# A change to a kernel

A Trainium2 kernel in raw Bass. Each change is traced through the code before it is run; then its result is given, and at the end why.

## The inputs

The reference program's inputs, by name, type and shape:

~~~text
x: float32 [64, 64, 16, 16]
L0_conv_gamma1: float32 [64]
L0_conv_beta1: float32 [64]
L0_conv_w1: float32 [64, 64, 3, 3]
L0_conv_gamma2: float32 [64]
L0_conv_beta2: float32 [64]
L0_conv_w2: float32 [64, 64, 3, 3]
L0_conv_pat: int32 [3, 3]
L0_ffn_router_w: float32 [8, 64]
L0_ffn_w1: float32 [8, 682, 64]
L0_ffn_w2: float32 [8, 64, 682]
L0_ffn_w3: float32 [8, 682, 64]
~~~

## The kernel

This version passes the check below. Parts that the changes do not touch are left out, as marked.

~~~python
from contextlib import ExitStack
import concourse.bass as bass
from concourse import mybir
ALU = mybir.AluOpType
ACT = mybir.ActivationFunctionType
AX = mybir.AxisListType
F32 = mybir.dt.float32
F32R = mybir.dt.float32r
BF16 = mybir.dt.bfloat16
I32 = mybir.dt.int32
ROUND = 1.5 * 2.0 ** 23
LEVELS = 15.0
NOT_CHOSEN = -1e30
def conv_moe_kernel(nc, x, gamma1, beta1, w1, gamma2, beta2, w2, pat, router_w, ew1, ew2, ew3, out):
    N, C, H, W = x.shape
    E, HID, _ = ew1.shape
    HW = H * W
    HALF = N // 2
    S = 512
    IMG = S // HW
    NS = HALF * HW // S
    G = S // 128
    GH = 2 * G
    NP = NS // 2
    GP = 2 * GH
    TOK = N * HW
    TAPS = 9
    ROW = C + 2
    T = 512
    TH = T // 2
    REG = TOK + T
    DUMMY = E * REG
    SNAPS = tuple(range(4, NS + 1))
    FULL = [(2 * TOK * n // NS - E * (T - 1)) // T // 4 * 4 for n in SNAPS]
    ROWS_AHEAD, ROWS_PER_TILE = 100, 3.2
    NF = FULL[-1]
    NH = ((2 * TOK - NF * T) // TH + E - 1 + 1) // 2 * 2
    NT = NF + NH // 2
    NPAD = E * (TH // 128)
    HT = HID // 128
    HR = HID - HT * 128
    KT = HT + 1
    WST = (2 * HT + 1) * 128
    LV = len(SNAPS)
    TAIL3 = 64
    assert NS == 16 and C == 64 and E == 8 and KT == 6 and HR <= 64 and NT % 4 == 0
    xv = x.rearrange("(h p i) c a b -> h p c i (a b)", h=2, i=2 * IMG)
    outv = out.rearrange("(h p i) c a b -> h p c i (a b)", h=2, i=2 * IMG)
    xs = nc.dram_tensor("expert_rows", [E * REG + TH, ROW], F32).ap()
    yout = nc.dram_tensor("result_rows", [2 * TOK, C], F32).ap()
    wsc = nc.dram_tensor("expert_w13", [E * 128, WST], F32).ap()
    w2sc = nc.dram_tensor("expert_w2", [E * 128, KT * C], F32).ap()
    with ExitStack() as ctx:
        def sb(name, shape, dt=F32):
            return ctx.enter_context(nc.sbuf_tensor(name, shape, dt))
        def sem(name):
            return ctx.enter_context(nc.semaphore(name))
        bank = [ctx.enter_context(nc.psum_tensor(f"bank{i}", [128, 512], F32)) for i in range(8)]
        ident = sb("ident", [128, 128])
        same_half = sb("same_half", [128, 128])
        pair = sb("pair", [128, 128])
        half_col = sb("half_col", [128, 2])
        fold = sb("fold", [128, C])
        before = sb("before", [128, 128], BF16)
        ident_bf = sb("ident_bf", [128, 128], BF16)
        ones_bf = sb("ones_bf", [128, 128], BF16)
        centre = sb("centre_half", [128, 128])
        first_pref = sb("first_pref", [128, GP, E])
        expert_no = sb("expert_no", [128, LV, E])
        region = sb("region", [128, LV, E])
        tile_no = sb("tile_no", [128, 1])
        pad_off = sb("pad_off", [128, TH // 128, E])
        token0 = sb("token0", [128, GP])
        pad_rows = sb("pad_rows", [128, 2, ROW])
        silu_first = sb("silu_first", [128, 1])
        xb = sb("x_all", [128, NS * S])
        yb = sb("y_and_rows", [128, NS * GH * ROW])
        rows_all = yb[:, :].rearrange("p (s g r) -> p s g r", s=NS, g=GH)
        cb = sb("conv1_all", [128, NS * S])
        gb = sb("gamma_beta", [128, 4])
# ... lines 81 to 120 left out
        gate = sb("gates", [128, 2, NS, GH])
# ... lines 122 to 142 left out
        def carve(*shape):
            n = 1
            for d in shape:
                n *= d
            v = cb[:, free[0]:free[0] + n]
            free[0] += n
            assert free[0] <= NS * S
            if len(shape) == 1:
                return v
            names = "abc"[:len(shape)]
            return v.rearrange(f"p ({' '.join(names)}) -> p {' '.join(names)}",
                               **{names[i]: shape[i] for i in range(1, len(shape))})
# ... lines 155 to 164 left out
        yk = [[t[:, p * GP * C:(p + 1) * GP * C] for p in range(NP)] for t in (yb, cb)]
# ... lines 166 to 179 left out
        y_rdy = sem("y_ready")
        x_res = sem("x_plus_y_done")
        th_rdy = sem("tanh_ready")
        wm_rdy = sem("wmax_ready")
# ... lines 184 to 194 left out
        bva_rdy = sem("bn_var_ready")
        aff_rdy = sem("affine_ready")
        y_cen = sem("centred_copied")
        st_rdy = sem("norm_stats_ready")
# ... lines 199 to 224 left out
        ex_go = sem("exp_go")
        dummy_out = sem("dummy_out")
        map_rdy = sem("map_cols_ready")
        mapT_rdy = sem("map_turned")
        tmap_rdy = sem("tile_map_ready")
        padi_rdy = sem("pad_slots_ready")
        pad_out = sem("pad_out")
        xr_in = [[sem(f"{n}_rows_in{u}") for u in range(2)] for n in ("tile", "second")]
        wt_in = [[sem(f"{n}_w_in{u}") for u in range(2)] for n in ("tile", "second")]
        split_rdy = sem("split_ready")
        xt_rdy = sem("xT_ready")
        xt_sb = sem("xT_copied")
        h1_rdy = sem("h1_ready")
        h3_rdy = sem("h3_ready")
        silu_rdy = sem("silu_ready")
        mul_rdy = sem("hidden_ready")
        w2_rdy = sem("w2_done")
        y_sb = sem("y_copied")
        ro_rdy = sem("rows_out_ready")
        yr_sb = sem("y_rows_ready")
        y_out = [sem(f"y_scatter{v}") for v in range(4)]
        yk_in = [sem(f"results_in{p}") for p in range(NP)]
        gate_rdy = sem("gates_ready")
        g0_rdy = sem("gated_first_ready")
        g2_rdy = sem("gated_second_ready")
        g1_rdy = sem("gated_sum_ready")
        fin_rdy = sem("sum_turned")
        o_rdy = sem("out_ready")
        o_out = sem("out_stored")
        passed = sem("passed")
        def wait_apart(eng, sem_, value):
            eng.wait_ge(sem_, value)
            eng.sem_inc(passed, 1)
        def stripe(t, s):
            return t[:, bass.ds(s * S, S)]
        def pipelined(eng, front, back, n):
            front(0, 0)
            front(1, 1)
            back(0, 0)
            front(2, 0)
            back(1, 1)
            with eng.Fori(1, n // 2 - 1) as turn:
                i = 2 * turn
                front(i + 1, 1)
                back(i, 0)
                front(i + 2, 0)
                back(i + 1, 1)
            front(n - 1, 1)
            back(n - 2, 0)
            back(n - 1, 1)
        def pairs(eng, step):
            step(0, first=True)
            with eng.Fori(1, NP - 2) as p:
                step(p)
            step(NP - 2, last=2)
            step(NP - 1, last=1)
        def tiles(eng, tile):
            for v in range(4):
                tile(v, v, (0, 0, 0), first=v == 0)
            with eng.Fori(1, NF // 4 - 1) as four:
                for v in range(4):
                    tile(4 * four + v, v, (0, 0, 0))
            tile(NF - 4, 0, (0, 0, 0))
            tile(NF - 3, 1, (0, 0, 0))
            tile(NF - 2, 2, (0, 0, 1))
            tile(NF - 1, 3, (0, 1, 1))
            with eng.Fori(NF // 4, NT // 4 - 1) as four:
                for v in range(4):
                    tile(4 * four + v, v, (1, 1, 1))
# ... lines 294 to 301 left out
        def w_bank(b):
            return bank[6 + b % 2]
# ... lines 304 to 307 left out
        fin_ps = [bank[0:2], bank[2:4]]
        def gate_of(k, p):
            return gate[:, k, 2 * p:2 * p + 2, :].rearrange("p a g -> p (a g)").unsqueeze(2).broadcast_to([128, GP, C])
        NSMALL = 2 + 1 + 1
        block = ctx.enter_context(nc.Block())
        @block.sync
        def _(sp):
            for p in range(NP):
                if p >= 2:
                    sp.wait_ge(x_in[p % 2], 32 * (p // 2))
# ... lines 318 to 333 left out
            def weights_in(e):
                for k, w in enumerate((ew1, ew3)):
                    we = w.rearrange("e h c -> e (h c)")
                    sp.dma_start(wr[:, k, :, :].rearrange("p t c -> p (t c)"),
                                 we[bass.ds(e, 1), 0:HT * 128 * C].rearrange("a (p n) -> (a p) n", p=128)
                                 ).then_inc(w_in, 16)
                    sp.dma_start(wt[TAIL3 * k:TAIL3 * k + HR, :],
                                 we[bass.ds(e, 1), HT * 128 * C:HID * C].rearrange("a (p n) -> (a p) n", p=HR)
                                 ).then_inc(w_in, 16)
            def weights2_in(e):
                sp.dma_start(wr2[:], ew2[bass.ds(e, 1), :, :].rearrange("a c h -> (a c) h")).then_inc(w2_in, 16)
            def weights_out(e):
                sp.dma_start(wsc[bass.ds(e * 128, 128), :], wstk[:].bitcast(F32)).then_inc(w_out, 16)
                sp.dma_start(w2sc[bass.ds(e * 128, 128), :], w2s[:].rearrange("p k c -> p (k c)")).then_inc(w_out, 16)
# ... lines 348 to 360 left out
            def scattered(stripes):
                for u in range(2):
                    sp.wait_ge(scat[u], 16 * 2 * GH * ((stripes + 1 - u) // 2))
            def load_rows(j, u, two=0):
                sp.wait_ge(split_rdy, j + 1)
                n = T >> two
                for i in range(1 + two):
                    at = tmap[0:1, two, bass.ds(2 * j - 2 * NF + i if two else j, 1)]
                    src = sp.value_load(at, min_val=0, max_val=DUMMY if two else DUMMY - T)
                    sp.dma_start(xrow[u][:, 2 * i:2 * i + n // 128, :],
                                 xs[bass.ds(src, n), :].rearrange("(p g) c -> p g c", g=n // 128)
                                 ).then_inc(xr_in[i][u], 16)
            def load_weights(j, u, two=0, first=False):
                for i in range(1 + two):
                    at = tmap[0:1, 2 + two, bass.ds(2 * j - 2 * NF + i if two else j, 1)]
                    exp = sp.value_load(at, min_val=0, max_val=(E - 1) * 128)
                    if not first and i == 0:
                        sp.wait_ge(h1_rdy, KT * j - KT)
                    sp.dma_start(wbuf[i][u].bitcast(F32), wsc[bass.ds(exp, 128), :]).then_inc(wt_in[i][u], 16)
                    if not first and i == 0:
                        sp.wait_ge(w2_rdy, KT // 2 * j - KT // 2 + 2)
                    sp.dma_start(w2buf[i][u].rearrange("p k c -> p (k c)"), w2sc[bass.ds(exp, 128), :]
                                 ).then_inc(wt_in[i][u], 16)
            scattered(SNAPS[0])
            for u in range(2):
                load_rows(u, u)
                load_weights(u, u, first=True)
            for u in range(2):
                load_rows(2 + u, u)
            for j in range(2, NF - 2):
                load_weights(j, j % 2)
                if j + 2 in FULL:
# ... lines 393 to 396 left out
            for u in range(2):
                load_weights(NF - 2 + u, u)
                load_rows(NF + u, u, two=1)
            with sp.Fori(NF // 2, NT // 2 - 1) as pair_:
                j = 2 * pair_
                for u in range(2):
# ... lines 403 to 406 left out
            for v in range(4):
                sp.wait_ge(y_out[v], 64 * (NT // 4))
            for p in range(NP):
                for k in range(2):
                    sp.dma_start(yk[k][p].rearrange("q (i n) -> q i n", i=2),
                                 yout[p * 4 * S + k * TOK:(p + 1) * 4 * S + k * TOK, :]
                                 .rearrange("(i q g) c -> q i (g c)", i=2, g=GH)).then_inc(yk_in[p], 16)
            for p in range(NP):
                sp.wait_ge(o_rdy, 2 * p + 6)
                for h in range(2):
                    sp.dma_start(outv[h, p], xb[64 * h:64 * h + 64, 2 * S * p:2 * S * (p + 1)]
                                 .rearrange("c (i p) -> c i p", i=2 * IMG)).then_inc(o_out, 16)
            sp.wait_ge(o_out, 32 * NP)
        @block.gpsimd
        def _(pool):
            def made(ins, n=[0]):
                n[0] += 1
                ins.then_inc(p_step, 1)
                pool.wait_ge(p_step, n[0])
            made(nc.gpsimd.memset(ident[:], 0.0))
            made(nc.gpsimd.affine_select(out=ident[:], in_=ident[:], compare_op=ALU.not_equal, fill=1.0,
                                         base=0, pattern=[[-1, 128]], channel_multiplier=1))
            made(nc.gpsimd.tensor_copy(ident_bf[:], ident[:]))
            made(nc.gpsimd.memset(before[:], 1.0))
            made(nc.gpsimd.affine_select(out=before[:], in_=before[:], compare_op=ALU.is_gt, fill=0.0,
                                         base=0, pattern=[[1, 128]], channel_multiplier=-1))
            iota = lambda t, pattern, base, cm: made(nc.gpsimd.iota(t, pattern=pattern, base=base,
                   channel_multiplier=cm, allow_small_or_imprecise_dtypes=True))
            iota(first_pref[:], [[0, GP], [-1, E]], E, 0)
            iota(expert_no[:], [[0, LV], [1, E]], 0, 0)
            iota(region[:], [[0, LV], [1, E]], 0, 0)
            iota(tile_no[:], [[0, 1]], 0, 1)
            iota(pad_off[:], [[128, TH // 128], [0, E]], 0, 1)
            iota(token0[:], [[2 * S, 2], [1, GH]], 0, GH)
            made(nc.gpsimd.memset(ones_bf[:], 1.0))
            pool.sem_inc(const_p, 1)
            for t in (chosen, rwt, wblk, *qpad):
                ins = nc.gpsimd.memset(t[:], 0.0)
            ins.then_inc(zero_p, 1)
            pool.wait_ge(small_in, 16 * NSMALL)
            made(nc.gpsimd.tensor_copy(patf[:], pati[:]))
            pool.wait_ge(wq_rdy, 4)
            wv = wc[:].rearrange("o k (i t) -> o (k i) t", t=TAPS)
            nc.gpsimd.tensor_tensor(wv, wv, patf[:].unsqueeze(1).broadcast_to([C, 2 * C, TAPS]),
                                    ALU.mult).then_inc(wmask_rdy, 1)
            pool.wait_ge(aff_rdy, 1)
            with pool.Fori(0, NS) as s:
                nc.gpsimd.tensor_tensor(stripe(xb, s), stripe(xb, s), stripe(yb, s), ALU.add).then_inc(x_res, 1)
            def scatter_row(i):
                s, k, g = i // (2 * GH), i % (2 * GH) // GH, i % GH
                u = s % 2
                if i % (2 * GH) == 0:
                    wait_apart(pool, slot_rdy, s + 1)
                    if s >= 2:
                        wait_apart(pool, scat[u], (s - u) * 128)
                nc.gpsimd.indirect_dma_start(
                    xs, bass.IndirectOffsetOnAxis(ap=slot_all[:, s, k * GH + g:k * GH + g + 1], axis=0),
                    rows_all[:, s, g, :], None).then_inc(scat[u], 16)
            def scatter_y(j, v):
                wait_apart(pool, yr_sb, j + 3)
                for g in range(4):
                    nc.gpsimd.indirect_dma_start(
                        yout, bass.IndirectOffsetOnAxis(ap=destc[v][:, g:g + 1], axis=0),
                        yrow[v][:, g, :], None, bounds_check=2 * TOK - 1, oob_is_err=False
                    ).then_inc(y_out[v], 16)
            def scatter_pad(i):
                if i == 0:
                    wait_apart(pool, padi_rdy, 1)
                nc.gpsimd.indirect_dma_start(
                    xs, bass.IndirectOffsetOnAxis(ap=padi_flat[:, i:i + 1], axis=0),
                    pad_rows[:, 0, :], None).then_inc(pad_out, 16)
            padi_flat = padi[:].rearrange("p i e -> p (i e)")
            done, padded = 0, 0
            for j in range(NF - 2):
                upto = min(int(ROWS_AHEAD + ROWS_PER_TILE * j), 2 * GH * NS)
                while done < upto:
                    scatter_row(done)
# ... lines 484 to 489 left out
            assert done == 2 * GH * NS and padded == NPAD
            for j in range(NF - 2, NT):
                scatter_y(j, j % 4)
            pool.wait_ge(gate_rdy, 1)
            for p in range(NP):
                pool.wait_ge(yk_in[p], 32)
                y = yk[1][p].rearrange("p (g c) -> p g c", g=GP)
                nc.gpsimd.tensor_tensor(y, y, gate_of(1, p), ALU.mult).then_inc(g2_rdy, 1)
        @block.scalar
        def _(act):
# ... lines 500 to 504 left out
            def square(p):
                v = p % 2
                for u in range(2):
                    s = 2 * p + u
                    act.wait_ge(cen_rdy, s + 1)
                    if u == 0:
                        act.wait_ge(var_rdy, p)
                    nc.scalar.activation(sqs[v][:, u, :], cen_ps[v][u][:], ACT.Square).then_inc(sq_rdy, 1)
                    nc.scalar.activation(stripe(yb, s), cen_ps[v][u][:], ACT.Copy).then_inc(y_cen, 1)
            def sd(p):
                act.wait_ge(sd_rdy, 2 * p + 1)
                nc.scalar.activation(st[:, 1, :], st[:, 0, :], ACT.Sqrt).then_inc(sd_rdy, 1)
# ... lines 517 to 537 left out
            def blocks(k):
                act.wait_ge(wT_rdy, k + 1)
                turned = w_bf[k].rearrange("p (t c) -> p t c", t=TAPS)
                nc.scalar.activation(wblk[0:64, k, :, 0:64], turned[0:64], ACT.Copy)
                nc.scalar.activation(wblk[64:128, k, :, 64:128], turned[64:128], ACT.Copy).then_inc(wb_rdy, 1)
# ... lines 543 to 553 left out
            def affine(l, s, u):
                act.wait_ge(qp_rdy, s + l * NS + 1)
                nc.scalar.activation(qt[u][:], stripe(cb if l else yb, s), ACT.Relu,
                                     bias=aff[:, l, 1:2], scale=aff[:, l, 0:1]).then_inc(q_rdy, 1)
            def keep_conv1(s, u):
                act.wait_ge(cv_rdy, s + 3)
                nc.scalar.activation(stripe(cb, s), conv_ps[u][:], ACT.Copy).then_inc(c1_rdy, 1)
            act.wait_ge(bva_rdy, 1)
            nc.scalar.activation(bt[:, 0, 1:2], bt[:, 0, 0:1], ACT.Sqrt).then_inc(bsd_rdy, 1)
            act.wait_ge(aff_rdy, 1)
            pipelined(act, lambda s, u: affine(0, s, u), keep_conv1, NS)
            act.wait_ge(bva_rdy, 2)
            nc.scalar.activation(bt[:, 1, 1:2], bt[:, 1, 0:1], ACT.Sqrt).then_inc(bsd_rdy, 1)
            act.wait_ge(aff_rdy, 2)
            def squares(p):
                for u in range(2):
                    s = 2 * p + u
                    act.wait_ge(x1_rdy, s + 3)
                    nc.scalar.activation(stripe(xb, s), x1[u][:], ACT.Copy).then_inc(x1_kept, 1)
                for u in range(2):
                    act.wait_ge(rT_rdy, 2 * p + u + 1)
                    nc.scalar.activation(sq[:, u, :], rT_ps[u][:], ACT.Square).then_inc(rs_rdy, 1)
            def route(p, first=False, last=0):
                act.wait_ge(rsd_rdy, 2 * p + 1)
                nc.scalar.activation(st[:, 1, :], st[:, 0, :], ACT.Sqrt).then_inc(rsd_rdy, 1)
                if not last:
                    for u in range(2):
                        affine(1, 2 * p + 4 + u, u)
                if not first:
                    wait_apart(act, w_out, 32 * p)
                for b in range(3):
                    n = min(512, WST - 512 * b)
                    act.wait_ge(wt_ps, 4 * p + b + 1)
                    nc.scalar.activation(wstk[:, 512 * b:512 * b + n], w_bank(b)[:, 0:n],
# ... lines 588 to 603 left out
            def silu(j, k):
                m = 128 if k < HT else HR
                act.wait_ge(h1_rdy, KT * j + k + 1)
                nc.scalar.activation(sbuf[k % 3][0:m, :], h1_ps[k % 3][0:m, :], ACT.Silu).then_inc(silu_rdy, 1)
            def copy_xT(j, u):
                act.wait_ge(xt_rdy, j + 1)
                nc.scalar.activation(xT[0][u][:], turn_ps[:], ACT.Copy)
                nc.scalar.activation(xT[1][u][0:C, :], turn_ps[C:2 * C, :], ACT.Copy)
                nc.scalar.activation(xT[1][u][C:2 * C, :], turn_ps[0:C, :], ACT.Copy).then_inc(xt_sb, 1)
            def copy_y(j, u):
                act.wait_ge(w2_rdy, KT // 2 * j + KT // 2 + 2)
                act.wait_ge(ro_rdy, j + 1)
                nc.scalar.activation(ysb[u], y_ps[:], ACT.Copy).then_inc(y_sb, 1)
            def tile(j, v, two, first=False, last=0):
                u = v % 2
                if not first:
                    copy_y(j - 1, 1 - u)
                for k in range(KT):
                    silu(j, k)
                if last != 1:
                    copy_xT(j + 1, 1 - u)
            copy_xT(0, 0)
            tiles(act, tile)
            copy_y(NT - 1, 1)
            act.wait_ge(gate_rdy, 1)
            for p in range(NP):
                act.wait_ge(yk_in[p], 32)
                y = yk[0][p].rearrange("p (g c) -> p g c", g=GP)
                for g in range(GP):
                    ins = nc.scalar.activation(y[:, g, :], y[:, g, :], ACT.Copy,
                                               scale=gate[:, 0, 2 * p + g // GH, g % GH:g % GH + 1])
                ins.then_inc(g0_rdy, 1)
        @block.vector
        def _(dve):
            class Chain:
                base = 0
                def begin(self, n=0, per=0):
                    self.at, self.k, self.per = n, 0, per
                    return self
                def __call__(self, ins, *between):
                    self.k += 1
                    ins.then_inc(self.sem, 1)
                    for work in between:
                        work()
                    dve.wait_ge(self.sem, self.base + self.at * self.per + self.k)
                def end(self):
                    assert self.k == self.per, self.k
            def chain(name):
                c = Chain()
                c.sem = sem(name)
                return c
            V = nc.vector
            one = chain("vector_straight").begin()
            dve.sem_inc(o_rdy, 4)
            for s_ in (qp_rdy, x1_rdy, split_rdy, yr_sb):
                dve.sem_inc(s_, 2)
            dve.sem_inc(mul_rdy, 3)
            for s_ in (rn_rdy, ch_rdy, y_rdy):
                dve.sem_inc(s_, 1)
            V.memset(wt[:], 0.0)
            V.memset(w2s[:], 0.0).then_inc(w_zero, 1)
            V.memset(run[:], 0.0)
            one(V.memset(pad_rows[:], 0.0))
            one(V.memset(pad_rows[:, :, C:C + 1], float(1 << 20)))
            one(V.memset(same_half[:], 0.0))
            V.memset(same_half[0:64, 0:64], 1.0 / C)
# ... lines 670 to 676 left out
            for h in range(2):
                one(V.tensor_scalar(pair[:, C * h:C * h + C], fold[:], 0.5, None, ALU.mult))
            one(V.tensor_scalar(region[:], region[:], float(REG), None, ALU.mult))
            one(V.tensor_copy(base[:], region[:, 0, :]))
            V.tensor_copy(token[:], token0[:]).then_inc(const_v, 1)
            dve.wait_ge(th_rdy, 1)
            V.tensor_reduce(wmax[:], wc[:], AX.X, ALU.max, apply_absolute_value=True).then_inc(wm_rdy, 1)
            one(V.tensor_reduce(rwm[:], rw[:], AX.X, ALU.add))
            one(V.tensor_scalar(rwm[:], rwm[:], -1.0 / C, None, ALU.mult))
            V.tensor_scalar(rwc[:, 0, :], rw[:], rwm[:, 0:1], None, ALU.add)
            V.tensor_scalar(rwc[:, 1, :], rw[:], rwm[:, 0:1], None, ALU.add).then_inc(rr_rdy, 1)
            dve.wait_ge(wmt_rdy, 1)
            one(V.tensor_reduce(wmax_row[:], wmt_ps, AX.X, ALU.max))
            V.tensor_copy(wmax_spread[:], wmax_row[:].broadcast_to([2, C])).then_inc(wmr_rdy, 1)
            def rstd(c, *between):
                var, sd_, r, w = (st[:, k] for k in range(4))
                fill = [(f,) for f in between] + [()] * (4 - len(between))
                c(V.reciprocal(r, sd_), *fill[0])
                c(V.tensor_tensor(w, var, r, ALU.mult), *fill[1])
                c(V.tensor_tensor(w, w, r, ALU.mult), *fill[2])
                c(V.tensor_scalar(w, w, -0.5, 1.5, ALU.mult, ALU.add), *fill[3])
                c(V.tensor_tensor(r, r, w, ALU.mult))
            ln = chain("vector_layernorm")
            def variance(p):
                dve.wait_ge(var_rdy, p + 2)
                V.tensor_scalar(st[:, 0, :], var_ps[p % 2][:, 0:GP], 1e-6, None, ALU.add).then_inc(sd_rdy, 1)
            def spread(p):
                c = ln.begin(p, 5)
                dve.wait_ge(sd_rdy, 2 * p + 2)
                rstd(c)
                dve.wait_ge(bc_rdy, 2 * p + 2)
                V.tensor_copy(wide[:], st[:, 2, :].unsqueeze(2).broadcast_to([128, GP, C])).then_inc(rstd_rdy, 1)
                c.end()
            def norm(p, u):
                s = 2 * p + u
                dve.wait_ge(bc_rdy, s + 3)
                dve.wait_ge(y_cen, s + 1)
                V.tensor_tensor(stripe(yb, s), stripe(yb, s), bc_ps[u][:], ALU.mult).then_inc(y_rdy, 1)
            def stats0(p):
                for u in range(2):
                    s = 2 * p + u
                    dve.wait_ge(y_rdy, s + 2)
                    V.bn_stats(bn[:, 0, s, :], stripe(yb, s)).then_inc(st_rdy, 1)
            variance(0)
            dve.wait_ge(wma_rdy, 1)
            one(V.tensor_scalar(wrec[:], wma_ps, 2.0, None, ALU.mult))
            V.reciprocal(wrec[:], wrec[:]).then_inc(wrec_rdy, 1)
            spread(0)
            for p in range(1, NP):
                variance(p)
                norm(p - 1, 0)
                spread(p)
                norm(p - 1, 1)
                stats0(p - 1)
            norm(NP - 1, 0)
            norm(NP - 1, 1)
            stats0(NP - 1)
            dve.wait_ge(st_rdy, NS)
            V.memset(hbuf[HT], 0.0)
# ... lines 736 to 739 left out
            def batch_norm(l, of):
# ... lines 741 to 760 left out
                V.scalar_tensor_tensor(aff[:, l, 1:2], gb[:, 2 * l + 1:2 * l + 2], LEVELS, t[:, 3:4],
                                       ALU.mult, ALU.subtract).then_inc(aff_rdy, 1)
            q_chain = chain("vector_quant")
            def quant_round(l, s, u):
                dve.wait_ge(q_rdy, s + l * NS + 1)
                V.tensor_scalar(qt[u][:], qt[u][:], LEVELS, ROUND, ALU.min, ALU.add).then_inc(q_chain.sem, 1)
            def quant_pad(l, s, u):
                dve.wait_ge(q_chain.sem, s + l * NS + 1)
                dve.wait_ge(cv_rdy, s + l * NS + 1)
                V.tensor_scalar(qpad[u][:, :, 1:H + 1, 1:W + 1],
                                qt[u][:].rearrange("p (i a b) -> p i a b", i=IMG, a=H), -ROUND, None,
                                ALU.add).then_inc(qp_rdy, 1)
            def quantise(l, s, u):
                quant_round(l, s, u)
                quant_pad(l, s, u)
            b_chain = chain("vector_conv1_stats")
            def stats1(s, u):
                dve.wait_ge(c1_rdy, s + 3)
                c = b_chain.begin(s, 1)
                c(V.bn_stats(bn[:, 1, bass.ds(s, 1), :].rearrange("p a n -> p (a n)"), stripe(cb, s)))
                c.end()
            dve.wait_ge(gb_in, 16 * 8)
            batch_norm(0, 1.0)
            pipelined(dve, lambda s, u: quantise(0, s, u),
                      lambda s, u: None if isinstance(s, int) and s == 0 else stats1(s - 1, 1 - u), NS)
            stats1(NS - 1, 1)
            batch_norm(1, 1.0 / (LEVELS * LEVELS))
            r_chain = chain("vector_route")
            def add_conv(p, u):
                s = 2 * p + u
                dve.wait_ge(cv_rdy, s + NS + 3)
                dve.wait_ge(x_res, NS)
                dve.wait_ge(x1_kept, s + 1)
                dve.wait_ge(lg_rdy, p + 1)
                V.scalar_tensor_tensor(x1[u][:], conv_ps[u][:], 1.0 / (LEVELS * LEVELS), stripe(xb, s),
                                       ALU.mult, ALU.add).then_inc(x1_rdy, 1)
            def of_pair(t, p):
                v = t[:, bass.ds(2 * p, 2)]
                return v.rearrange("p a g e -> p (a g) e") if len(t.shape) == 4 else v.rearrange("p a g -> p (a g)")
            def route(p, first=False, last=0):
                c = r_chain.begin(p, 21)
                wideof = lambda a, n: a.unsqueeze(2).broadcast_to([128, a.shape[1], n])
                wr_ = wr[:].rearrange("p k t c -> p (k t) c")
                rows_p = of_pair(rows_all, p)
                lgs, m2 = of_pair(lg, p), of_pair(top2, p)
                def high():
                    dve.wait_ge(w_in, 64 * p + 64)
                    V.tensor_copy(wsp[:, 0:2 * HT, 0, :], wr_)
                    V.tensor_copy(wsp[:, 2 * HT, 0, :], wt[:]).then_inc(ws_rdy, 1)
                def low(n):
                    def work():
                        dve.wait_ge(ws_rdy, 2 * p + 1)
                        a = slice(4 * n, min(4 * n + 4, 2 * HT))
                        ins = V.tensor_tensor(wsp[:, a, 1, :], wr_[:, a], wsp[:, a, 0, :].bitcast(F32), ALU.subtract)
                        if 4 * n + 4 >= 2 * HT:
                            V.tensor_tensor(wsp[:, 2 * HT, 1, :], wt[:], wsp[:, 2 * HT, 0, :].bitcast(F32), ALU.subtract
                                            ).then_inc(ws_rdy, 1)
                    return work
                def norm_rows(u):
                    def work():
                        rows_s = rows_all[:, bass.ds(2 * p + u, 1)].rearrange("p a g r -> p (a g) r")
                        ins = V.tensor_tensor(rows_s[:, :, 0:C], rT_ps[u][:].rearrange("p (g c) -> p g c", c=C),
                                              wideof(st[:, 2, GH * u:GH * u + GH], C), ALU.mult)
                        if u == 1:
                            ins.then_inc(rn_rdy, 1)
                    return work
                next_conv = [lambda u=u: add_conv(p + 1, u) if last != 1 else None for u in range(2)]
                quant = [lambda f=f, u=u: f(1, 2 * p + 4 + u, u) if not last else None
                         for f in (quant_round, quant_pad) for u in range(2)]
                assert 2 * HT <= 12
                dve.wait_ge(rs_rdy, 2 * p + 2)
                c(V.tensor_reduce(st[:, 0], sq[:].rearrange("p u (g c) -> p (u g) c", c=C), AX.X, ALU.add))
                V.tensor_scalar(st[:, 0], st[:, 0], 1.0 / C, 1e-5, ALU.mult, ALU.add).then_inc(rsd_rdy, 1)
                high()
# ... lines 835 to 837 left out
                c(V.tensor_tensor(ra[:], lg_ps.rearrange("p (g e) -> p g e", e=E), wideof(st[:, 2], E), ALU.mult),
                  norm_rows(0))
                c(V.tensor_reduce(m1[:], ra[:], AX.X, ALU.max), norm_rows(1))
                c(V.tensor_tensor(lgs, ra[:], wideof(m1[:], E), ALU.subtract),
                  lambda: V.tensor_copy(rows_p[:, :, C], token[:]))
                c(V.scalar_tensor_tensor(rb[:], lgs, 0.0, first_pref[:], ALU.is_equal, ALU.mult), next_conv[0])
                c(V.tensor_reduce(mm[:], rb[:], AX.X, ALU.max), next_conv[1])
                c(V.tensor_tensor(oh[:, 0], rb[:], wideof(mm[:], E), ALU.is_equal),
                  lambda: V.tensor_copy(rows_p[:, :, C + 1], mm[:]))
                c(V.scalar_tensor_tensor(ra[:], oh[:, 0], NOT_CHOSEN, lgs, ALU.mult, ALU.add), quant[0])
                c(V.tensor_reduce(m2, ra[:], AX.X, ALU.max), quant[1])
                c(V.tensor_tensor(rb[:], ra[:], wideof(m2, E), ALU.is_equal),
                  lambda: V.tensor_scalar(token[:], token[:], float(4 * S), None, ALU.add))
                c(V.tensor_tensor(rb[:], rb[:], first_pref[:], ALU.mult))
                c(V.tensor_reduce(mm[:], rb[:], AX.X, ALU.max))
                c(V.tensor_tensor(oh[:, 1], rb[:], wideof(mm[:], E), ALU.is_equal))
                V.tensor_tensor(chosen[:, 0:GP, :], oh[:, 0], oh[:, 1], ALU.add).then_inc(ch_rdy, 1)
# ... lines 855 to 859 left out
                c(V.tensor_tensor(rk[:], oh[:], pos[:, 0:GP, :].unsqueeze(1).broadcast_to([128, 2, GP, E]), ALU.mult),
                  lambda: V.tensor_copy(base[:], pos[:, GP, :]),
                  lambda: V.tensor_copy(bases[:, bass.ds(2 * p, 2)], pos[:, GH:GP + 1:GH, :]))
                c(V.tensor_reduce(slot_f[:], rk[:], AX.X, ALU.add))
                V.tensor_copy(slot_all[:, bass.ds(2 * p, 2)].rearrange("p i (k g) -> p k i g", k=2),
                              slot_f[:].rearrange("p k (i g) -> p k i g", i=2)).then_inc(slot_rdy, 2)
# ... lines 866 to 873 left out
            V.memset(mm[:], 0.0).then_inc(ex_go, 1)
            tiles_of, begin, cnt, a, in_, tmp = (tm[:, k] for k in range(6))
            flat = lambda v: v.rearrange("p l e -> p (l e)")
            cum = tm[:, 6]
# ... lines 878 to 880 left out
            V.tensor_copy(padi[:], padf[:]).then_inc(padi_rdy, 1)
            one(V.tensor_scalar(tmp, cnt, -(T / 2 - 0.5), 1.0 / T, ALU.add, ALU.mult))
            one(V.tensor_scalar(cum, tmp, ROUND, -ROUND, ALU.add, ALU.add))
            V.memset(begin[:, 0, :], 0.0)
            one(V.tensor_copy(begin[:, 1:LV, :], cum[:, 0:LV - 1, :]))
            one(V.tensor_tensor(tiles_of, cum, begin, ALU.subtract))
            Z = LV * E
            def less_before(out_, of):
                n = of.shape[1]
                one(V.tensor_copy(run[:, 0, Z:Z + n], of))
                step, at = 1, 0
                while step < n:
                    one(V.tensor_tensor(run[:, 1 - at, Z:Z + n], run[:, at, Z:Z + n],
                                        run[:, at, Z - step:Z - step + n], ALU.add))
                    step, at = 2 * step, 1 - at
                one(V.tensor_tensor(out_, of, run[:, at, Z:Z + n], ALU.subtract))
            less_before(flat(tmp), flat(tiles_of))
            def place(a_, in_t, less_, n_of, start, rows_, reg, exps, col):
                one(V.tensor_scalar(a_, less_, tile_no[:, 0:1], None, ALU.add))
                one(V.tensor_tensor(in_t, a_, n_of, ALU.is_lt))
                one(V.scalar_tensor_tensor(in_t, a_, 0.0, in_t, ALU.is_ge, ALU.mult))
                one(V.scalar_tensor_tensor(a_, a_, float(rows_), start, ALU.mult, ALU.add))
                one(V.tensor_tensor(a_, a_, reg, ALU.add))
                one(V.tensor_tensor(a_, a_, in_t, ALU.mult))
                one(V.tensor_reduce(tcol[:, col:col + 1], a_, AX.X, ALU.add))
                if col:
                    one(V.tensor_reduce(tcol[:, 4:5], in_t, AX.X, ALU.add))
                one(V.tensor_tensor(in_t, in_t, exps, ALU.mult))
                one(V.tensor_reduce(tcol[:, 2 + col:3 + col], in_t, AX.X, ALU.add))
            one(V.tensor_scalar(begin, begin, float(T), None, ALU.mult))
            place(flat(a), flat(in_), flat(tmp), flat(tiles_of), flat(begin), T, flat(region[:]),
                  flat(expert_no[:]), 0)
            V.tensor_copy(twide[:, 0, :], tcol[:, 2:3].broadcast_to([128, 128])).then_inc(map_rdy, 1)
            dve.wait_ge(mapT_rdy, 1)
            V.tensor_scalar(expert_of[:, 0, :], bank[5][:, 128:256], -1.0, float(E), ALU.mult, ALU.add)
            V.tensor_copy(tmap[:, 0, :], bank[5][0:1, 0:128])
            V.tensor_scalar(tmap[:, 2, :], bank[5][0:1, 128:256], 128.0, None, ALU.mult).then_inc(tmap_rdy, 1)
            rest, first, nh, ah, inh, less = (th[:, k] for k in range(6))
            one(V.tensor_scalar(first, tmp[:, LV - 1, :], float(NF), 0.0, ALU.add, ALU.max))
            one(V.tensor_tensor(first, first, tiles_of[:, LV - 1, :], ALU.min))
            one(V.scalar_tensor_tensor(first, first, float(T), begin[:, LV - 1, :], ALU.mult, ALU.add))
            one(V.tensor_tensor(rest, cnt[:, LV - 1, :], first, ALU.subtract))
            one(V.tensor_scalar(nh, rest, TH / 2 - 0.5, 1.0 / TH, ALU.add, ALU.mult))
            one(V.tensor_scalar(nh, nh, ROUND, -ROUND, ALU.add, ALU.add))
            less_before(less, nh)
            place(ah, inh, less, nh, first, TH, region[:, 0, :], expert_no[:, 0, :], 1)
            one(V.tensor_scalar(tcol[:, 4:5], tcol[:, 4:5], -float(DUMMY), float(DUMMY), ALU.mult, ALU.add))
            V.tensor_tensor(tcol[:, 1:2], tcol[:, 1:2], tcol[:, 4:5], ALU.add)
            V.tensor_copy(twide[:, 1, :], tcol[:, 3:4].broadcast_to([128, 128])).then_inc(map_rdy, 1)
            dve.wait_ge(mapT_rdy, 2)
            V.tensor_scalar(expert_of[:, 1, :], bank[5][:, 384:512], -1.0, float(E), ALU.mult, ALU.add)
            V.tensor_copy(tmap[:, 1, :], bank[5][0:1, 256:384])
            V.tensor_scalar(tmap[:, 3, :], bank[5][0:1, 384:512], 128.0, None, ALU.mult).then_inc(tmap_rdy, 1)
            d_chain = chain("vector_split")
            def split(j, u, two=0):
                c = d_chain.begin(j, 2)
                dve.wait_ge(xr_in[0][u], (j - u) * 8 + 16)
                if two:
                    dve.wait_ge(xr_in[1][u], (j - NF - u) * 8 + 16)
                if not isinstance(j, int) or j >= 2:
                    dve.wait_ge(xt_rdy, j - 1)
                xr = xrow[u][:, :, 0:C]
                n = 4 >> two
                for i in range(1 + two):
                    at = bass.ds(2 * j - 2 * NF + i if two else j, 1)
                    ins = V.tensor_scalar(second[u][:, n * i:n * i + n], xrow[u][:, n * i:n * i + n, C + 1],
                                          expert_of[:, two, at], float(TOK), ALU.not_equal, ALU.mult)
                c(ins)
                V.tensor_tensor(dest_all[:, bass.ds(j, 1), :].rearrange("p a g -> p (a g)"), second[u][:],
# ... lines 950 to 953 left out
            def hidden(j, u, k):
                n = KT * j + k
                m = 128 if k < HT else HR
                dve.wait_ge(silu_rdy, n + 1)
                if k < HT:
                    dve.wait_ge(h3_rdy, HT * j + k + 1)
                    h3 = h3_ps[k % 3][:]
                else:
                    h3 = h1_ps[k % 3][TAIL3:TAIL3 + HR, :]
                dve.wait_ge(w2_rdy, KT // 2 * j + k // 2)
                V.tensor_tensor(hbuf[k][0:m, :], sbuf[k % 3][0:m, :], h3, ALU.mult).then_inc(mul_rdy, 1)
            def rows_out(j, v):
                dve.wait_ge(ro_rdy, j + 3)
                if not isinstance(j, int) or j >= 4:
                    dve.wait_ge(y_out[v], (j - v) * 16)
                V.tensor_reduce(yrow[v], turn_ps[:].rearrange("p (g h c) -> p g c h", g=4, h=2), AX.X, ALU.add)
                V.tensor_copy(destc[v][:], dest_all[:, bass.ds(j, 1), :].rearrange("p a g -> p (a g)")
                              ).then_inc(yr_sb, 1)
            def tile(j, v, two, first=False, last=0):
                u = v % 2
                for k in range(KT):
                    hidden(j, u, k)
                    if k == 1 and not first:
                        rows_out(j - 1, (v - 1) % 4)
                if not last:
                    split(j + 2, u, two[2])
            split(0, 0)
            split(1, 1)
            tiles(dve, tile)
            rows_out(NT - 1, 3)
            g0, g1 = gate[:, 0], gate[:, 1]
            dve.wait_ge(ex_rdy, 2)
            one(V.tensor_reduce(gsum[:], lg[:], AX.X, ALU.add))
            one(V.reciprocal(g0, gsum[:]))
            one(V.tensor_tensor(g1, top2[:], g0, ALU.mult))
            one(V.scalar_tensor_tensor(gsum[:], g0, 1e-9, g1, ALU.add, ALU.add))
            one(V.reciprocal(gsum[:], gsum[:]))
            for k in range(2):
                ins = V.tensor_tensor(gate[:, k], gate[:, k], gsum[:], ALU.mult)
            ins.then_inc(gate_rdy, 1)
            def add(p):
                for u in range(2):
                    s = 2 * p + u
                    dve.wait_ge(fin_rdy, s + 9)
                    V.tensor_tensor(stripe(xb, s), stripe(xb, s), fin_ps[p % 2][u][:], ALU.add).then_inc(o_rdy, 1)
            for p in range(NP):
                dve.wait_ge(g2_rdy, p + 1)
                dve.wait_ge(g0_rdy, p + 1)
                V.tensor_tensor(yk[0][p], yk[0][p], yk[1][p], ALU.add).then_inc(g1_rdy, 1)
                if p:
                    add(p - 1)
            add(NP - 1)
        @block.tensor
        def _(pe):
            mm = nc.tensor.matmul
            pe.sem_inc(fin_rdy, 8)
            for s_ in (bc_rdy, cv_rdy, w2_rdy, ro_rdy):
                pe.sem_inc(s_, 2)
            for s_ in (var_rdy, lg_rdy):
                pe.sem_inc(s_, 1)
            pe.wait_ge(const_p, 1)
            pe.wait_ge(const_v, 1)
            def centred(p):
                for u in range(2):
                    s = 2 * p + u
                    pe.wait_ge(x_in[p % 2], (p // 2) * 32 + 32)
                    if p >= 2:
                        pe.wait_ge(y_cen, s - 3)
                    mm(cen_ps[p % 2][u][:], centre[:], stripe(xb, s), start=True, stop=True).then_inc(cen_rdy, 1)
            def var(p):
                pe.wait_ge(sq_rdy, 2 * p + 2)
                for g in range(2 * G):
                    ins = mm(var_ps[p % 2][:, 2 * g:2 * g + 2],
                             sqs[p % 2].rearrange("p u n -> p (u n)")[:, 128 * g:128 * g + 128], half_col[:],
                             start=True, stop=True)
                ins.then_inc(var_rdy, 1)
            def spread(p):
                pe.wait_ge(rstd_rdy, p + 1)
                for u in range(2):
                    if p >= 1:
                        pe.wait_ge(y_rdy, 2 * p + u)
                    for g in range(G):
                        ins = nc.tensor.transpose(bc_ps[u][:, 128 * g:128 * g + 128],
                                                  wide[:].rearrange("p g c -> p (g c)")[:, S * u + 128 * g:S * u + 128 * g + 128],
                                                  ident[:])
                    ins.then_inc(bc_rdy, 1)
# ... lines 1040 to 1046 left out
            def turn_conv_weights(k):
                pe.wait_ge(wq_rdy, k + 5)
                for t in range(TAPS):
                    ins = nc.tensor.transpose(w_bf[k][:, C * t:C * t + C],
                                              wdup[:, k, t, :, :].rearrange("o d i -> o (d i)"), ident_bf[0:C, 0:C])
                ins.then_inc(wT_rdy, 1)
            for p in range(NP):
                if p + 2 < NP:
                    centred(p + 2)
                if p + 1 < NP:
                    var(p + 1)
                spread(p)
                if p >= NP - 2:
                    turn_conv_weights(p - NP + 2)
            pe.wait_ge(wb_rdy, 2)
            pe.wait_ge(rr_rdy, 1)
            nc.tensor.transpose(bank[7][:, 0:E], rwc[:].rearrange("e d c -> e (d c)"), ident[0:E, 0:E]).then_inc(rT2, 1)
            def pair_up(l):
                pe.wait_ge(agg_rdy, l + 1)
                mm(bank[6][:, 0:2], pair[:], mv2[:, l, :], start=True, stop=True).then_inc(pr_rdy, 1)
            def conv(l, s, u):
                pe.wait_ge(qp_rdy, s + l * NS + 3)
                if l == 0:
                    pe.wait_ge(c1_rdy, s + 1)
                else:
                    pe.wait_ge(x1_rdy, s + 1)
                for t in range(TAPS):
                    ky, kx = divmod(t, 3)
                    ins = mm(conv_ps[u][:], wblk[:, l, t, :], qpad[u][:, :, ky:ky + H, kx:kx + W],
                             start=t == 0, stop=t == TAPS - 1)
                ins.then_inc(cv_rdy, 1)
# ... lines 1078 to 1094 left out
            def conv_pair(p):
                for u in range(2):
                    conv(1, 2 * p + u, u)
            def stack_weights(p):
# ... lines 1099 to 1111 left out
                nc.tensor.transpose(w_bank(3)[0:HR, C * HT:C * KT], wr2[:, HT * 128:HID],
                                    ident[0:C, 0:C]).then_inc(wt_ps, 1)
            def route(p, first=False, last=0):
                stack_weights(p)
                if last != 1:
# ... lines 1117 to 1130 left out
            for i in range(2):
                pe.wait_ge(map_rdy, i + 1)
                mm(bank[5][0:1, 256 * i:256 * i + 128], tcol[:, i:i + 1], ident[:], start=True, stop=True)
                mm(bank[5][:, 256 * i + 128:256 * i + 256], twide[:, i, :], ident[:], start=True, stop=True
                   ).then_inc(mapT_rdy, 1)
            def turn(j, u, first=False):
                pe.wait_ge(split_rdy, j + 3)
                if not first:
                    pe.wait_ge(yr_sb, j + 1)
                for g in range(4):
                    ins = nc.tensor.transpose(turn_ps[:, 128 * g:128 * g + 128],
                                              hl[u][:, g, :, :].rearrange("p d c -> p (d c)"), ident[:])
                ins.then_inc(xt_rdy, 1)
            def up(j, u, k, two=0):
                n = KT * j + k
                if k == 0:
                    pe.wait_ge(wt_in[0][u], (j - u) * 16 + 32)
                    if two:
                        pe.wait_ge(wt_in[1][u], (j - NF - u) * 16 + 32)
                    pe.wait_ge(xt_sb, j + 1)
                pe.wait_ge(mul_rdy, n + 1)
# ... lines 1152 to 1162 left out
            def down(j, u, k, two=0):
                if k == 0:
                    pe.wait_ge(y_sb, j + 1)
                wait_apart(pe, mul_rdy, KT * j + k + 5)
                for e in range(1 + two):
                    rows_ = slice(TH * e, TH * e + (T >> two))
                    for i in range(k, k + 2):
                        h = 64 * (i % 2)
                        ins = mm(y_ps[h:h + 64, rows_], w2buf[e][u][:, i, :], hbuf[i][:, rows_],
                                 start=i < 2 and e == 0, stop=i >= KT - 2 and e == two)
                ins.then_inc(w2_rdy, 1)
            def rows_out(j, u, last=False):
                pe.wait_ge(y_sb, j + 2)
                if not last:
                    pe.wait_ge(xt_sb, j + 2)
                else:
                    pe.wait_ge(yr_sb, j + 2)
                for g in range(4):
                    ins = nc.tensor.transpose(turn_ps[:, 128 * g:128 * g + 128], ysb[u][:, 128 * g:128 * g + 128],
                                              ident[:])
                ins.then_inc(ro_rdy, 1)
            def tile(j, v, two, first=False, last=0):
                u = v % 2
                for k in range(KT):
                    up(j, u, k, two[0])
                    if k == 2 and not first:
                        rows_out(j - 1, 1 - u)
                if last != 1:
                    turn(j + 1, 1 - u, first)
                for k in range(0, KT, 2):
                    down(j, u, k, two[0])
# ... lines 1194 to 1204 left out
_INS = ['x', 'L0_conv_gamma1', 'L0_conv_beta1', 'L0_conv_w1', 'L0_conv_gamma2', 'L0_conv_beta2', 'L0_conv_w2',
        'L0_conv_pat', 'L0_ffn_router_w', 'L0_ffn_w1', 'L0_ffn_w2', 'L0_ffn_w3']
def kernel(**inputs):
# ... lines 1208 to 1213 left out
    for name in _INS:
        a = np.ascontiguousarray(inputs[name])
        arrays[f"in_{name}"] = a
        args.append(nc.dram_tensor(f"in_{name}", a.shape, mb.dt.from_np(a.dtype), kind="ExternalInput").ap())
    shape = inputs['x'].shape
    args.append(nc.dram_tensor("out_0", shape, mb.dt.from_np(np.dtype("float32")), kind="ExternalOutput").ap())
# ... lines 1220 to 1223 left out
~~~

## The check

Each version is built for the chip and then run in the instruction-level simulator with its race detector on. The run must end, and the outputs must be finite and agree with the reference within bounds. A version can fail by a data race, a semaphore race, a deadlock, NaN or inf, wrong values, a read of memory that it has not written, or a refusal by the build. The simulator fills memory that was never written with NaN and refuses most reads of bytes that still belong to an earlier tile.

## Change 1, to the kernel above

~~~diff
--- before.py
+++ after.py
@@ -43,6 +43,7 @@
     WST = (2 * HT + 1) * 128
     LV = len(SNAPS)
     TAIL3 = 64
+    ACT_GROUPS = 12
     assert NS == 16 and C == 64 and E == 8 and KT == 6 and HR <= 64 and NT % 4 == 0
     xv = x.rearrange("(h p i) c a b -> h p c i (a b)", h=2, i=2 * IMG)
     outv = out.rearrange("(h p i) c a b -> h p c i (a b)", h=2, i=2 * IMG)
@@ -246,6 +247,7 @@
         yk_in = [sem(f"results_in{p}") for p in range(NP)]
         gate_rdy = sem("gates_ready")
         g0_rdy = sem("gated_first_ready")
+        g0v_rdy = sem("gated_first_rest_ready")
         g2_rdy = sem("gated_second_ready")
         g1_rdy = sem("gated_sum_ready")
         fin_rdy = sem("sum_turned")
@@ -445,13 +447,17 @@
             ins.then_inc(zero_p, 1)
             pool.wait_ge(small_in, 16 * NSMALL)
             made(nc.gpsimd.tensor_copy(patf[:], pati[:]))
+            def residual(s):
+                pool.wait_ge(y_rdy, s + 2)
+                nc.gpsimd.dma_start(stripe(xb, s), stripe(yb, s), accum_op=ALU.add).then_inc(x_res, 16)
+            for s in range(4):
+                residual(s)
             pool.wait_ge(wq_rdy, 4)
             wv = wc[:].rearrange("o k (i t) -> o (k i) t", t=TAPS)
             nc.gpsimd.tensor_tensor(wv, wv, patf[:].unsqueeze(1).broadcast_to([C, 2 * C, TAPS]),
                                     ALU.mult).then_inc(wmask_rdy, 1)
-            pool.wait_ge(aff_rdy, 1)
-            with pool.Fori(0, NS) as s:
-                nc.gpsimd.tensor_tensor(stripe(xb, s), stripe(xb, s), stripe(yb, s), ALU.add).then_inc(x_res, 1)
+            for s in range(4, NS):
+                residual(s)
             def scatter_row(i):
                 s, k, g = i // (2 * GH), i % (2 * GH) // GH, i % GH
                 u = s % 2
@@ -629,7 +635,7 @@
             for p in range(NP):
                 act.wait_ge(yk_in[p], 32)
                 y = yk[0][p].rearrange("p (g c) -> p g c", g=GP)
-                for g in range(GP):
+                for g in range(ACT_GROUPS):
                     ins = nc.scalar.activation(y[:, g, :], y[:, g, :], ACT.Copy,
                                                scale=gate[:, 0, 2 * p + g // GH, g % GH:g % GH + 1])
                 ins.then_inc(g0_rdy, 1)
@@ -789,7 +795,7 @@
             def add_conv(p, u):
                 s = 2 * p + u
                 dve.wait_ge(cv_rdy, s + NS + 3)
-                dve.wait_ge(x_res, NS)
+                dve.wait_ge(x_res, 16 * NS)
                 dve.wait_ge(x1_kept, s + 1)
                 dve.wait_ge(lg_rdy, p + 1)
                 V.scalar_tensor_tensor(x1[u][:], conv_ps[u][:], 1.0 / (LEVELS * LEVELS), stripe(xb, s),
@@ -916,9 +922,10 @@
             V.tensor_copy(tmap[:, 0, :], bank[5][0:1, 0:128])
             V.tensor_scalar(tmap[:, 2, :], bank[5][0:1, 128:256], 128.0, None, ALU.mult).then_inc(tmap_rdy, 1)
             rest, first, nh, ah, inh, less = (th[:, k] for k in range(6))
-            one(V.tensor_scalar(first, tmp[:, LV - 1, :], float(NF), 0.0, ALU.add, ALU.max))
-            one(V.tensor_tensor(first, first, tiles_of[:, LV - 1, :], ALU.min))
-            one(V.scalar_tensor_tensor(first, first, float(T), begin[:, LV - 1, :], ALU.mult, ALU.add))
+            one(V.tensor_scalar(a, tmp, float(NF), 0.0, ALU.add, ALU.max))
+            one(V.tensor_tensor(a, a, tiles_of, ALU.min))
+            one(V.tensor_reduce(first, a.rearrange("p l e -> p e l"), AX.X, ALU.add))
+            one(V.tensor_scalar(first, first, float(T), None, ALU.mult))
             one(V.tensor_tensor(rest, cnt[:, LV - 1, :], first, ALU.subtract))
             one(V.tensor_scalar(nh, rest, TH / 2 - 0.5, 1.0 / TH, ALU.add, ALU.mult))
             one(V.tensor_scalar(nh, nh, ROUND, -ROUND, ALU.add, ALU.add))
@@ -996,7 +1003,16 @@
                     s = 2 * p + u
                     dve.wait_ge(fin_rdy, s + 9)
                     V.tensor_tensor(stripe(xb, s), stripe(xb, s), fin_ps[p % 2][u][:], ALU.add).then_inc(o_rdy, 1)
+            def scale_rest(p):
+                dve.wait_ge(yk_in[p], 32)
+                y = yk[0][p].rearrange("p (g c) -> p g c", g=GP)[:, ACT_GROUPS:GP, :]
+                V.tensor_tensor(y, y, gate_of(0, p)[:, ACT_GROUPS:GP, :], ALU.mult).then_inc(g0v_rdy, 1)
+            dve.wait_ge(gate_rdy, 1)
+            scale_rest(0)
             for p in range(NP):
+                if p + 1 < NP:
+                    scale_rest(p + 1)
+                dve.wait_ge(g0v_rdy, p + 1)
                 dve.wait_ge(g2_rdy, p + 1)
                 dve.wait_ge(g0_rdy, p + 1)
                 V.tensor_tensor(yk[0][p], yk[0][p], yk[1][p], ALU.add).then_inc(g1_rdy, 1)
~~~

### Trace

1. Hunks in order.
- A new constant `ACT_GROUPS = 12`.
- A new semaphore `g0v_rdy`.
- Pool: `residual(s)` issues an accumulating DMA yb→xb per stripe, `x_res` += 16 each. Four are issued before `wait_ge(wq_rdy, 4)` and twelve after the mask multiply. The `aff_rdy` wait and the Pool add loop are gone.
- ACT: the final gate scaling covers g 0..11 instead of 0..15.
- DVE `add_conv`: waits `x_res` at 16*NS = 256.
- DVE tile map: `first` is computed over all levels, using `a` (tm slice 3).
- DVE tail: `scale_rest` scales groups 12..15 of `yk[0][p]`, increments `g0v_rdy`, and is waited on before the sum.

2. Is the yb stripe final when the DMA reads it? DVE does `dve.sem_inc(s_, 1)` for `y_rdy`, and each norm adds one in stripe order. After norm of s=0 the value is 2, after s=7 it is 9, and after s=15 it is 17. The Pool waits for s+2, that is 2, 9 and 17. Each wait needs exactly the norm of its own stripe. All these increments come from DVE, in order. The DMA reads finished bytes.

3. Who else reads or writes `stripe(xb, s)` at that time? The load DMA wrote it; `centred` waits `x_in` before its matmul reads it. `cen_rdy` releases ACT's square, `sq_rdy` releases PE's variance, and then `sd_rdy`, `rstd_rdy`, `bc_rdy` and norm follow. So `y_rdy` at s+2 comes after both the load and the only printed early reader of that stripe. `centred(p + 2)` runs ahead but touches other stripes. The printed edges cover the removed `aff_rdy` wait for xb.

4. Does anything write yb while a DMA may still be reading? `affine(0, ...)` and `bn_stats` only read it. The next printed writer is `norm_rows`, through `rows_all`, which aliases yb with 528 columns a stripe against 512. Row s=0 therefore overlaps stripes 0 and 1, so completion of more than one DMA is needed. The convolution results of a pair go through `add_conv` before its route can use x1: route(0) waits `rs_rdy` at 2, produced by ACT after `x1_rdy` at s+3 = 3 and 4. `x1_rdy` starts at 2, so both come from `add_conv(0, u)`, which waited `x_res` at 256. That closes the alias.

5. Is 256 a full count? Sixteen DMAs at 16 each give 256, the maximum. The Trainium skill (DMA: Bandwidth & Descriptors) warns that in-flight DMAs sharing a semaphore make partial values ambiguous. Here the only printed wait is the total, which no subset can reach. No printed line waits for a partial value.

6. Is the accumulating DMA legal? The same page ties accumulate to the GpSimd queue, and this is `nc.gpsimd.dma_start`. Both sides are F32 [128, 512] in SBUF, with no cast. It also warns that an accumulate beside another access of the same bytes loses writes. The sixteen destinations are disjoint stripes, each one written once, and later writers (ACT's x1 copy in `squares`) follow `x1_rdy`, after `x_res` at 256. DVE reads xb in `add_conv` after the same wait.

7. Can the four early residuals block a cycle? `residual(3)` waits `y_rdy` at 5, that is `norm(1, 1)`, in DVE's trip p=2. That trip first needs `spread(2)`, hence `sd_rdy` from ACT's trip 2 and PE's spread for pair 1. The Pool's multiply gives `wmask_rdy`, which now comes only after that. DVE's printed loop never waits for `wmask_rdy`. PE's `turn_conv_weights` waits `wq_rdy` at 5 and 6 only at p = 6 and 7, after its spreads of pairs 0 to 6. ACT's place for its mask wait lies in lines 517 to 537, left out. A cycle would need ACT to wait for the mask before its square root of pair 2. The printed lines do not show this; it stays the open point. `wrec_rdy`, which the levels need, is raised before `spread(0)`.

8. Do the other twelve residuals block? They wait for norms 4 to 15, up to `y_rdy` 17. These need PE's trips 6 and 7, with `spread` first and the weight turn behind it. The mask multiply is already issued before them, so PE's wait on `wq_rdy` is not held by these. Later Pool work waits for `slot_rdy`, much later.

9. Tile map: is `a` free? `place(flat(a), ...)` was its last user, with every step waited through `one`. `less_before` gives `of` minus the inclusive sum, so `tmp` is minus the exclusive prefix. `place` reads `tmp` as `less_` without writing it. Then `a` = min(max(NF − prefix, 0), tiles): the tiles of each (level, expert) inside the first NF. For a level wholly inside, this is its `tiles_of`. Summed over 13 levels and multiplied by T, it is `begin` of the last level plus T times the last level's clamped part, which is the old formula when earlier levels fit. `cum` does not fall as counts grow, so no `tiles_of` is negative. Where earlier levels would not fit, the new sum follows the actual cut.

10. Shapes: `a` is [128, 13, 8], rearranged to [128, 8, 13], reduced over the last axis into `first` [128, 8]. `begin` is not read again in the printed code after `place`. Each new op waits for the one before, and the straight chain has no fixed `per` count to contradict its extra increment.

11. Gate split: GP = 16. ACT covers 0..11 and DVE `[:, 12:16, :]`, together each group once. `gate_of(0, p)` is [128, 16, 64]; entry 12 is stripe 2p+1, g=4, matching ACT's `g // GH`, `g % GH`. Both DVE inputs start at partition 0. ACT and DVE write disjoint columns: 0..767 and 768..1023 of the 1024.

12. Order in the tail: DVE waits `gate_rdy`, then `yk_in[p]` at 32, its full two DMAs. For p=0 it scales 0, then 1, then waits `g0v_rdy` at 1, `g2_rdy`, `g0_rdy`, and adds. In a middle trip, p=4, it scales 5 and waits for 5 increments; at p=7 nothing is scaled and the wait for 8 has its eight increments. The in-place write is thus complete before the sum reads it. `yk_in[p + 1]` comes from SP, which issues all these loads without waiting on DVE's sum. No cycle arises.

13. Weighing: the riskiest new access is the asynchronous yb→xb accumulate beside the `rows_all` alias, closed by `dve.wait_ge(x_res, 16 * NS)`. The residual doubt is a hang if ACT's unprinted mask wait sits early. The printed lines give no fault, so a pass is the forecast.

Verdict before the run: it passes the check (chance of passing: 77 in 100).

### Result

The version passed the check. It also gave the right result on a Trainium2 chip.

## Why change 1 passed

A near version failed with a data race:

~~~text
RaceCondition: Single-core race (core 0)
READ(gates) without proper synchronization with prior op WRITE(gates) which is DVE instruction #1437, but this READ is only synchronized with DVE instructions through #1436.
Prior Instruction I-7772 : DVE TensorTensor wait:S[vector_straight]>=89 out=[dt.float32@gates_set:[[256, 128], [1, 128]]] in=[dt.float32@gates_set:[[256, 128], [1, 128]], dt.float32@gate_sum_set:[[128, 128], [1, 128]]] op=AluOpType.mult 
[cut]
~~~

From that version to this one:

~~~diff
--- before.py
+++ after.py
@@ -1008,4 +1008,5 @@
                 y = yk[0][p].rearrange("p (g c) -> p g c", g=GP)[:, ACT_GROUPS:GP, :]
                 V.tensor_tensor(y, y, gate_of(0, p)[:, ACT_GROUPS:GP, :], ALU.mult).then_inc(g0v_rdy, 1)
+            dve.wait_ge(gate_rdy, 1)
             scale_rest(0)
             for p in range(NP):
~~~

The easiest break is DVE reading `gate` just after writing it. The gate computation ends with two in-place multiplies, `V.tensor_tensor(gate[:, k], gate[:, k], gsum[:], ALU.mult)`, and only the second carries `ins.then_inc(gate_rdy, 1)`. Before the change, the later readers of `gate`, ACT and Pool, each waited for `gate_rdy`. The new `scale_rest` reads `gate_of(0, p)` on DVE itself, and its `dve.wait_ge(yk_in[p], 32)`, for the result loads, does not cover those multiplies.

The added `dve.wait_ge(gate_rdy, 1)` before `scale_rest(0)` orders it. The near version differs by that line alone. Its message names a write of 128 elements per partition of `gates` by I-7772, a multiply with `gate_sum` waiting for `vector_straight` at 89, and says the read is covered only through #1436, not #1437. The writer is likely the k=0 multiply, the half that `gate_of(0, p)` reads; the message prints no offset and does not name the reader, likely the multiply in `scale_rest(0)`.

The rule, from the message and the Trainium skill's VectorE page: program order on DVE does not make a read after write safe. That page also measures that one intervening DVE op removes the stale read, and the k=1 multiply stands between, so chip harm from the near version is unclear (not run).

The trace in hindsight. The forecast was right. Step 12 holds the deciding line, "DVE waits `gate_rdy`", but only lists it: it never says that DVE's own two gate multiplies were otherwise unordered with `scale_rest`. Step 13 names the `rows_all` alias as riskiest; step 4's closure of it, through `x_res` at 256, holds.

Step 8 is false in "These need PE's trips 6 and 7, with `spread` first and the weight turn behind it". Norms 4 to 15 need the spreads of trips 2 to 7, and `turn_conv_weights(0)` of trip 6 stands before `spread(7)`. Its conclusion survives because the mask multiply is issued before those twelve residuals.

Step 7 left a doubt on ACT's left-out lines; the pass settles that no hang arises.

To carry over. When a change adds a reader on the same Vector engine that wrote the operand, check that an explicit drain stands between, or that the reader waits on a semaphore raised by that write or by a later compute instruction of that engine, directly or through another engine that had waited for it; waits for its other operands cover it only if their producer had waited for that write.
